# A change to a kernel

A Trainium2 kernel in raw Bass. Each change is traced through the code before it is run; then its result is given, and at the end why.

## The inputs

From the reference program:

~~~python
kernel_name = 'mk_gnn_ffn_d2_gnn_r32_024f51'
~~~

The reference program's inputs, by name, type and shape:

~~~text
x: float32 [3125, 256]
src: int32 [50000]
dst: int32 [50000]
edge_attr_32: float32 [50000, 32]
L0_gnn_We0: float32 [32, 64]
L0_gnn_be0: float32 [64]
L0_gnn_We1: float32 [32, 64]
L0_gnn_be1: float32 [64]
L0_gnn_Wo0: float32 [256]
L0_gnn_bo0: float32 []
L0_gnn_Wo1: float32 [256]
L0_gnn_bo1: float32 []
L0_gnn_Wg0: float32 [256, 256]
L0_gnn_as0: float32 [4, 64]
L0_gnn_ad0: float32 [4, 64]
L0_gnn_Wge0: float32 [64, 256]
L0_gnn_ae0: float32 [4, 64]
L0_gnn_bg0: float32 [256]
L0_gnn_Wg1: float32 [256, 256]
L0_gnn_as1: float32 [1, 256]
L0_gnn_ad1: float32 [1, 256]
L0_gnn_Wge1: float32 [64, 256]
L0_gnn_ae1: float32 [1, 256]
L0_gnn_bg1: float32 [256]
L0_ffn_gate_w: float32 [256, 8]
L0_ffn_gate_b: float32 [8]
L0_ffn_w1: float32 [8, 256, 1024]
L0_ffn_b1: float32 [8, 1024]
L0_ffn_w2: float32 [8, 1024, 256]
L0_ffn_b2: float32 [8, 256]
L1_gnn_lin_w: float32 [1, 256]
L1_gnn_lin_b: float32 [1]
L1_ffn_W_fx: float32 [256, 512]
L1_ffn_b_fx: float32 [512]
L1_ffn_W_x: float32 [256, 512]
L1_ffn_b_x: float32 [512]
L1_ffn_W_slice: float32 [64, 64]
L1_ffn_b_slice: float32 [64]
L1_ffn_W_q: float32 [64, 64]
L1_ffn_W_k: float32 [64, 64]
L1_ffn_W_v: float32 [64, 64]
L1_ffn_W_out: float32 [512, 256]
L1_ffn_b_out: float32 [256]
L1_ffn_temperature: float32 [1, 8, 1, 1]
~~~

## The kernel

This version passes the check below. Parts that the changes do not touch are left out, as marked.

~~~python
from contextlib import ExitStack
import concourse.bass as bass
from concourse import mybir
P = 128
N, E, D = 3125, 50000, 256
NB = -(-N // P)
NP = NB * P
# ... lines 8 to 14 stand in the diff
ROW = 260
BIG = 1.0e30
LN_EPS = 1e-5
SLOPE = 0.2
NE, CAP, SLOTS, FF = 8, -(-5 * N // (4 * 8)), 512, 1024
HOPS = 5
SH, SD, SG = 8, 64, 64
ALU = mybir.AluOpType
ACT = mybir.ActivationFunctionType
AX = mybir.AxisListType.X
F32, I32, F16, BF16 = mybir.dt.float32, mybir.dt.int32, mybir.dt.float16, mybir.dt.bfloat16
def after(count):
    return count + 1
class Linked:
    def __init__(self, eng, sem, base=0):
        self.eng, self.sem, self.base, self.n = eng, sem, base, 0
    def __call__(self, instruction):
        self.n += 1
        instruction.then_inc(self.sem, 1)
        self.eng.wait_ge(self.sem, after(self.base + self.n))
class Space:
    def __init__(self, nc, ctx, tag):
        self.nc, self.ctx, self.tag, self.sems, self.from_zero = nc, ctx, tag, [], []
        ctx.callback(self.close)
    def close(self):
        self.nc.clear_and_free_semaphores(self.sems + self.from_zero)
    def block(self):
        self.arm()
        self.nc.all_engine_barrier()
        return self.nc.Block()
    def arm(self):
        for sem in self.sems:
            self.nc.gpsimd.sem_inc(sem, 1)
    def sb(self, name, shape, dt=F32):
        return self.ctx.enter_context(self.nc.sbuf_tensor(f"{self.tag}_{name}", shape, dt))
    def ps(self, name, shape=(P, 512), dt=F32):
        return self.ctx.enter_context(self.nc.psum_tensor(f"{self.tag}_{name}", list(shape), dt))
    def sem(self, name):
        self.sems.append(self.nc.alloc_semaphore(f"{self.tag}_{name}"))
        return self.sems[-1]
    def pool_sem(self, name):
        self.from_zero.append(self.nc.alloc_semaphore(f"{self.tag}_{name}"))
        return self.from_zero[-1]
def at(ap, i):
    s = ap[:, bass.ds(i, 1)] if len(ap.shape) == 2 else ap[:, bass.ds(i, 1), :]
    return s if len(ap.shape) == 2 else s.rearrange("p a f -> p (a f)")
def across(row, width):
    return row.rearrange("(a n) -> a n", a=1).to_broadcast([P, width])
def constants(nc, g):
    with ExitStack() as ctx:
        s = Space(nc, ctx, "cst")
        zero = s.sb("zero", [P, 2048])
        made, filled = s.sem("made"), s.sem("filled")
# ... lines 68 to 95 left out
def graph_tables(nc, g, io):
    with ExitStack() as ctx:
        s = Space(nc, ctx, "grf")
        GRP = 8
        dst_i = s.sb("dst_i", [P, ET], I32)
        digit = s.sb("digit", [P, ET], I32)
# ... lines 102 to 109 left out
        loaded, linked, hot, used = s.sem("loaded"), s.sem("linked"), s.sem("hot"), s.sem("used")
        counted, summed, table, rooted = s.sem("counted"), s.sem("summed"), s.sem("table"), s.sem("rooted")
        have = s.sem("have")
        with s.block() as block:
            @block.sync
            def _(sp):
                sp.dma_start(dst_i[:, :], io["dst_cols"]).then_inc(loaded, 16)
                sp.dma_start(g.src_i[:, :], io["src_cols"]).then_inc(loaded, 16)
            @block.vector
            def _(dve):
# ... lines 120 to 129 left out
                with dve.Fori(0, ET // GRP) as i:
                    dve.wait_ge(used, after(i))
                    nc.vector.tensor_tensor(
                        oh_low[:, bass.ds((i % 2) * GRP, GRP), :], count16[:, :].unsqueeze(1).to_broadcast([P, GRP, P]),
                        low[:, bass.ds(i * GRP, GRP)].unsqueeze(2).to_broadcast([P, GRP, P]), ALU.is_equal)
                    nc.vector.tensor_tensor(
                        oh_high[:, bass.ds((i % 2) * GRP, GRP), :],
                        count16[:, 0:NB].unsqueeze(1).to_broadcast([P, GRP, NB]),
                        high[:, bass.ds(i * GRP, GRP)].unsqueeze(2).to_broadcast([P, GRP, NB]),
                        ALU.is_equal).then_inc(hot, 1)
# ... lines 140 to 171 left out
            def _(pe):
                pe.wait_ge(hot, after(1))
                nc.tensor.matmul(hist[:, 0:NB], zero16[:, :], oh_high[:, 0, :], start=True, stop=False,
                                 skip_group_check=True)
                with pe.Fori(0, ET // GRP) as i:
                    pe.wait_ge(hot, after(i + 1))
# ... lines 178 to 187 left out
def inverse_root(dve, link, out, var, root, half):
    link(dve.reciprocal(out, root))
    link(dve.tensor_tensor(half, out, out, ALU.mult))
    link(dve.tensor_tensor(half, half, var, ALU.mult))
    link(dve.tensor_scalar(half, half, -0.5, 1.5, ALU.mult, ALU.add))
    link(dve.tensor_tensor(out, out, half, ALU.mult))
class Norm:
    def __init__(self, s):
        self.stats, self.pair = s.sb("stats", [P, NB, 6]), s.sb("pair", [P, NB, 2])
        self.mean, self.var = s.sb("mean", [P, NB]), s.sb("var", [P, NB])
        self.root, self.half, self.rstd = (s.sb(n, [P, NB]) for n in ("root", "half", "rstd"))
        self.varied, self.rooted = s.sem("varied"), s.sem("rooted")
    def on_vector(self, dve, sem, x):
        with dve.Fori(0, NB) as b:
# ... lines 202 to 211 left out
        inverse_root(dve, link, self.rstd[:, :], self.var[:, :], self.root[:, :], self.half[:, :])
# ... lines 213 to 217 left out
def pairs(eng, body):
    with eng.Fori(0, NB // 2) as j:
# ... lines 220 to 222 left out
def project_nodes(nc, g, io, layer, x_in, normalise):
# ... lines 224 to 226 left out
    with ExitStack() as ctx:
# ... lines 228 to 248 left out
        with s.block() as block:
            @block.sync
            def _(sp):
# ... lines 252 to 257 left out
                def body(blocks):
                    if normalise:
                        for b, i, j in blocks:
                            sp.wait_ge(fed[i], after(j + 1))
                            sp.dma_start(g.x_norm[bass.ds(b * P, P), :], xs[i][:, :]).then_inc(kept[i], 16)
                    for b, i, j in blocks:
                        sp.wait_ge(m_read[i], after(j + 1))
                        sp.dma_start(g.hx_rows[bass.ds(b * P, P), :], full[i][:, :]).then_inc(stored[i], 16)
# ... lines 266 to 269 left out
                for i, turns in ((0, -(-NB // 2)), (1, NB // 2)):
                    sp.wait_ge(stored[i], after(16 * turns))
                    if normalise:
                        sp.wait_ge(kept[i], after(16 * turns))
# ... lines 274 to 339 left out
def edge_terms(s, g, io, banks):
    COLS = 8
    WIDE = COLS * P // 2
    HT = sum(HEADS)
# ... lines 344 to 346 left out
        return room[0:rows, used[0] - width:used[0]]
    ea = part(2 * COLS * P, ED).rearrange("f (i c) -> f i c", i=2)
    we, be = part(2 * PH, ED), part(1)
    wge, ae, v = part(D), part(D), part(HT)
    hid = [part(WIDE) for i in range(2)]
    terms = part(HT * ET).rearrange("p (h j) -> p h j", h=HT)
    up, down = banks[0:2], banks[2]
    wts, linked, ready, out_done = (s.sem(n) for n in ("e_wts", "e_linked", "e_ready", "e_out_done"))
    came = [s.sem(f"e_came{i}") for i in range(2)]
    upped, activated, downed, copied = (s.sem(n) for n in ("upped", "activated", "downed", "copied"))
    turns = ET // COLS
    def on_sync(sp):
        for n in range(2):
            lo, hi = n * PH, (n + 1) * PH
            sp.dma_start(we[:, lo:hi], io[f"L0_gnn_We{n}"]).then_inc(wts, 16)
            sp.dma_start(be[lo:hi, :], io[f"L0_gnn_be{n}"].rearrange("(p a) -> p a", a=1)).then_inc(wts, 16)
            sp.dma_start(wge[lo:hi, :], io[f"L0_gnn_Wge{n}"]).then_inc(wts, 16)
            sp.dma_start(ae[lo:hi, :], io[f"L0_gnn_ae{n}"].rearrange("h f -> (h f)").rearrange(
                "(a n) -> a n", a=1).to_broadcast([PH, D])).then_inc(wts, 16)
        def load(j, i):
            sp.dma_start(ea[:, i, :], io["edge_attr"][:, bass.ds(j * COLS, COLS), :].rearrange(
                "f j p -> f (j p)")).then_inc(came[i], 16)
        load(0, 0)
        load(1, 1)
        with sp.Fori(0, turns // 2 - 1) as j:
            sp.wait_ge(upped, after(4 * j + 2))
            load(2 * j + 2, 0)
            sp.wait_ge(upped, after(4 * j + 4))
            load(2 * j + 3, 1)
        sp.wait_ge(upped, after(2 * (turns - 2)))
        load(turns - 1, 0)
        sp.wait_ge(copied, after(turns))
        sp.dma_start(g.edge_terms, terms[:, :, :]).then_inc(out_done, 16)
        sp.wait_ge(out_done, after(16))
    def on_vector(dve):
        link = Linked(dve, linked)
        dve.wait_ge(wts, after(16 * 8))
        link(dve.memset(v[:, :], 0.0))
        link(dve.tensor_tensor(wge[:, :], wge[:, :], ae[:, :], ALU.mult))
        for n, lo in ((0, 0), (1, HEADS[0])):
            link(dve.tensor_reduce(v[n * PH:(n + 1) * PH, lo:lo + HEADS[n]],
                                   wge[n * PH:(n + 1) * PH, :].rearrange("p (h f) -> p h f", h=HEADS[n]),
                                   AX, ALU.add))
        dve.sem_inc(ready, 1)
        with dve.Fori(0, turns) as j:
            dve.wait_ge(downed, after(2 * j + 2))
            dve.tensor_copy(terms[:, :, bass.ds(j * COLS, COLS)],
                            down[:, 0:COLS * HT].rearrange("p (c h) -> p h c", h=HT)).then_inc(copied, 1)
    def on_scalar(act):
        with act.Fori(0, turns) as j:
            for i in range(2):
                act.wait_ge(upped, after(2 * j + i + 1))
                act.wait_ge(downed, after(2 * j + i))
# ... lines 400 to 423 stand in the diff
    return on_sync, on_vector, on_scalar, on_tensor, over
def gather_small(s, g, io):
    half = RING // 2
    ring = s.sb("ring", [P, RING, SW])
    ids = g.ids
    now = [s.sb(f"now{i}", [P, half], I32) for i in range(2)]
    came = [s.pool_sem(f"came{k}") for k in range(RING)]
    listed = s.pool_sem("listed")
    picked, taken, gate = (s.sem(n) for n in ("picked", "taken", "gate"))
    def on_pool(pool):
        def issue(j, i):
            pool.tensor_copy(now[i][:, :], ids[:, bass.ds(j * RING + i * half, half)]).then_inc(picked, 1)
            pool.wait_ge(picked, after(2 * j + i + 1))
            pool.sem_inc(gate, 1)
            for k in range(half):
                pool.indirect_dma_start(
                    out=ring[:, i * half + k, :], out_offset=None, in_=g.small,
                    in_offset=bass.IndirectOffsetOnAxis(ap=now[i][:, k:k + 1], axis=0)
                ).then_inc(came[i * half + k], 16)
        def take(j, i):
            for k in range(half):
                pool.wait_ge(came[i * half + k], 16 * (j + 1))
            pool.tensor_copy(g.per_edge[:, bass.ds(j * RING + i * half, half), :],
                             ring[:, i * half:(i + 1) * half, :]).then_inc(taken, 1)
            pool.wait_ge(taken, after(2 * j + i + 1))
        pool.dma_start(ids[:, :], io["src_rows"]).then_inc(listed, 16)
        pool.wait_ge(listed, 16)
        issue(0, 0)
        issue(0, 1)
        with pool.Fori(1, ET // RING) as j:
            for i in range(2):
                take(j - 1, i)
                issue(j, i)
        take(ET // RING - 1, 0)
        take(ET // RING - 1, 1)
    return on_pool
def counts_and_gather(nc, g, io, c_sems, blocks, first_part):
    lo, hi = blocks
    with ExitStack() as ctx:
        s = Space(nc, ctx, f"cnt{lo}")
        BANK = 512
        banks = [(c, min(BANK, NP - c)) for c in range(0, NP, BANK)]
        n_act = (len(banks) + 1) // 2
        n_dve = len(banks) // 2
        DEPTH = 3
        HALF = NP // 2
        src_f = s.sb("src_f", [P, ET])
        number = s.sb("number", [P, NP], F16)
        oh_src = s.sb("oh_src", [P, DEPTH, NP], F16)
        oh_dst = s.sb("oh_dst", [P, DEPTH, P], F16)
        count16 = s.sb("count16", [P, P], F16)
        zero16 = s.sb("zero16", [P, P], F16)
        acc = [s.ps(f"acc{i}") for i in range(len(banks))]
        numbered, linked, ready, diag = (s.sem(n) for n in ("numbered", "linked", "ready", "diag"))
        hot, used, summed, act_read, dve_read = c_sems
        gather_on_pool = gather_small(s, g, io)
        edges = edge_terms(s, g, io, acc) if first_part else None
        with s.block() as block:
# ... lines 482 to 490 left out
            def bounds(eng, b):
                return (eng.value_load(g.tiles[0:1, bass.ds(b, 1)], min_val=0, max_val=ET - 1),
                        eng.value_load(g.tiles[0:1, bass.ds(b + 1, 1)], min_val=0, max_val=ET - 1))
            @block.vector
            def _(dve):
# ... lines 496 to 500 left out
                link(dve.tensor_scalar(src_f[:, :], g.src_i[:, :], float(-HALF), None, ALU.add))
# ... lines 502 to 506 left out
                def step(t, b):
# ... lines 508 to 510 left out
                    dve.tensor_scalar(at(oh_src, (t + b) % DEPTH), number[:, :], at(src_f, t), None,
                                      ALU.is_equal).then_inc(hot, 1)
                def block_sums(b, more):
                    first, last = bounds(dve, b)
                    with dve.If(last > first):
                        with dve.Fori(first + 1, last + 1) as t:
# ... lines 517 to 520 left out
                    for n, (c, width) in enumerate(banks):
                        if n % 2:
                            dve.tensor_copy(g.counts[:, bass.ds(b, 1), c:c + width].rearrange("p a f -> p (a f)"),
                                            acc[n][:, 0:width]).then_inc(dve_read, 1)
                step(bounds(dve, lo)[0], lo)
                with dve.Fori(lo, hi - 1) as b:
# ... lines 527 to 534 left out
            def _(act):
# ... lines 536 to 539 left out
                with act.Fori(lo, hi) as b:
                    act.wait_ge(summed, after(b + 1))
                    for n, (c, width) in enumerate(banks):
                        if n % 2 == 0:
                            act.activation(g.counts[:, bass.ds(b, 1), c:c + width].rearrange("p a f -> p (a f)"),
                                           acc[n][:, 0:width], ACT.Copy).then_inc(act_read, 1)
            @block.tensor
            def _(pe):
# ... lines 548 to 551 left out
                with pe.Fori(lo, hi) as b:
                    first, last = bounds(pe, b)
# ... lines 554 to 560 left out
                    with pe.Fori(first, last + 1) as t:
                        pe.wait_ge(hot, after(t + b + 1))
                        for n, (c, width) in enumerate(banks):
                            mm = pe.matmul(acc[n][:, 0:width], at(oh_dst, (t + b) % DEPTH),
                                           oh_src[:, bass.ds((t + b) % DEPTH, 1), c:c + width].rearrange("p a f -> p (a f)"),
# ... lines 566 to 571 left out
def edge_weights(nc, g, io, layer):
# ... lines 573 to 575 left out
    with ExitStack() as ctx:
# ... lines 577 to 579 left out
        dsts = s.sb("dsts", [P, 2 * ET], I32)
        before, here, tail = dsts[:, 0:ET], dsts[:, ET:], dsts[:, :].bitcast(F32)
# ... lines 582 to 601 left out
        with s.block() as block:
# ... lines 603 to 618 left out
            def _(pool):
                pool.wait_ge(stored, after(16))
                for b in range(NB):
                    pool.indirect_dma_start(
                        out=ends[:, b, :], out_offset=None, in_=g.edge_scan,
                        in_offset=bass.IndirectOffsetOnAxis(ap=g.seg_end[:, b:b + 1], axis=0)).then_inc(gathered, 16)
                pool.wait_ge(node_done, after(1))
                for b in range(NB):
                    pool.indirect_dma_start(
                        out=g.edge_fill, out_offset=bass.IndirectOffsetOnAxis(ap=g.seg_start[:, b:b + 1], axis=0),
                        in_=fill[:, b, :], in_offset=None, bounds_check=EP - 1, oob_is_err=False).then_inc(scattered, 16)
# ... lines 630 to 681 left out
                link(dve.tensor_tensor(top[:, :, :], top[:, :, :], self_v[:, :, :], ALU.max))
                link(dve.tensor_tensor(top[:, :, :], top[:, :, :], g.node_d[:, :, 0:H], ALU.add))
                link(dve.scalar_tensor_tensor(fill[:, :, H:2 * H], top[:, :, :], SLOPE, top[:, :, :], ALU.mult, ALU.max))
                link(dve.tensor_copy(fill[:, :, 0:H], g.node_d[:, :, 0:H]))
                dve.sem_inc(node_done, 1)
                link(dve.tensor_tensor(self_v[:, :, :], self_v[:, :, :], g.node_d[:, :, 0:H], ALU.add))
                link(dve.scalar_tensor_tensor(self_v[:, :, :], self_v[:, :, :], SLOPE, self_v[:, :, :], ALU.mult, ALU.max))
                link(dve.tensor_tensor(self_v[:, :, :], self_v[:, :, :], fill[:, :, H:2 * H], ALU.subtract))
                dve.sem_inc(weighed, 1)
                dve.wait_ge(spread, after(16))
                for c in range(2 * H):
                    scan_sum(uh[:, 0, :], pe_all[:, :, c], 0.0)
                    link(dve.tensor_copy(rows[:, 0, c:c + 1], uh[:, 0, ET - 1:ET]))
                carries(2 * H, 2 * H)
                for c in range(2 * H):
                    scan_sum(pe_all[:, :, c], pe_all[:, :, c], carry[:, 0, c:c + 1])
                link(dve.tensor_tensor(uh, vh, pe_all[:, :, 0:H].rearrange("p j h -> p h j"), ALU.add))
                link(dve.scalar_tensor_tensor(u[:, :], u[:, :], SLOPE, u[:, :], ALU.mult, ALU.max))
                link(dve.tensor_tensor(uh, uh, pe_all[:, :, H:2 * H].rearrange("p j h -> p h j"), ALU.subtract))
                dve.sem_inc(weighed, 1)
                for i, (c, n) in enumerate(chunks):
                    for h in range(H):
                        k = i * H + h
                        dve.wait_ge(turned_cols, after(k + 1))
                        dve.tensor_copy(g.w_cols[:, c:c + n, h], cols_ps[k % 2][:, 0:n]).then_inc(copied_cols, 1)
            @block.scalar
            def _(act):
                act.wait_ge(weighed, after(1))
                act.activation(g.w_self[:, :, 0:H], self_v[:, :, :], ACT.Exp).then_inc(exp_done, 1)
                act.wait_ge(weighed, after(2))
                act.activation(v[:, :].rearrange("p (j h) -> p h j", h=H), uh, ACT.Exp).then_inc(exp_done, 1)
            @block.tensor
            def _(pe):
                for n in range(2):
                    pe.wait_ge(summed_up, after(n + 1))
                    for k in range(4):
                        mm = pe.transpose(turn_ps[0:2 * H, k * P:(k + 1) * P], rows[:, k, :], g.ident[:, :])
                    mm.then_inc(transposed, 1)
                    pe.wait_ge(chained, after(n + 1))
                    for k in range(2):
                        mm = pe.transpose(back_ps[:, k * 2 * H:(k + 1) * 2 * H], chain[:, k, 0:P],
                                          g.ident[0:2 * H, 0:2 * H])
                    mm.then_inc(returned, 1)
                for i, (c, n) in enumerate(chunks):
                    pe.wait_ge(w_loaded[i], after(16))
                    for h in range(H):
                        k = i * H + h
                        if k >= 2:
                            pe.wait_ge(copied_cols, after(k - 1))
                        pe.transpose(cols_ps[k % 2][:, 0:n], by_tile[i][:, h:P * H:H],
                                     g.ident[0:n, 0:n]).then_inc(turned_cols, 1)
def aggregate(nc, g, io, layer, out_dram):
# ... lines 734 to 744 stand in the diff
        y, inv = s.sb("y", [P, R]), s.sb("inv", [P, H])
        bias = s.sb("bias", [P, D])
        zero = s.sb("zero", [P, P])
        acc = s.ps("acc", (P, 2, 512))
        yh = y[:, :].rearrange("p (h f) -> p h f", h=H)
        came = [s.pool_sem(f"came{k}") for k in range(RING)]
        picked, gate, in_order, freed, summed, read, loaded, finished, stored, consts, linked = (
            s.sem(n) for n in ("picked", "gate", "in_order", "freed", "summed", "read", "loaded", "finished", "stored",
                               "consts", "linked"))
        hot, used = ([s.sem(f"{n}{k}") for k in range(2)] for n in ("hot", "used"))
        residuals = [g.x_norm] if layer == 0 else [g.x_mid, g.x_norm, io["x"]]
        n_loads = 1 + len(residuals)
        n_links = 4 + len(residuals) + (layer == 0)
        def bounds(eng, b):
            return (eng.value_load(g.tile_pairs[0:1, bass.ds(b, 1)], min_val=0, max_val=ET // 2 - 1),
                    eng.value_load(g.tile_pairs[0:1, bass.ds(b + 1, 1)], min_val=0, max_val=ET // 2 - 1))
# ... lines 761 to 777 stand in the diff
                    for k in range(RING):
                        act.wait_ge(came[k], 16 * (j + 1))
                        act.sem_inc(in_order, 1)
            @block.sync
            def _(sp):
                sp.dma_start(bias[:, :], across(io[f"L0_gnn_bg{layer}"], D)).then_inc(consts, 16)
                with sp.Fori(0, NB) as b:
                    sp.wait_ge(finished, after(b))
                    sp.dma_start(own[:, :], g.hx_rows[bass.ds(b * P, P), :]).then_inc(loaded, 16)
                    for n, src in enumerate(residuals):
                        sp.dma_start(res[:, n, :], src[bass.ds(b * P, P), :]).then_inc(loaded, 16)
                    sp.wait_ge(finished, after(b + 1))
                    sp.dma_start(out_dram[bass.ds(b * P, P), :], y[:, 0:D]).then_inc(stored, 16)
                sp.wait_ge(stored, after(16 * NB))
# ... lines 792 to 798 stand in the diff
                    for k in range(2):
                        tile = 2 * p + k
                        dve.wait_ge(in_order, after(tile + 1))
                        dve.wait_ge(used[k], after(p + b))
                        row = ring[:, bass.ds(tile % RING, 1), 0:R].rearrange("p a (h f) -> p (a h) f", h=H)
                        weighted = dve.tensor_tensor(
                            msg[:, bass.ds((p + b) % 2 * 2 + k, 1), :].rearrange("p a (h f) -> p (a h) f", h=H), row,
                            g.w_cols[:, bass.ds(tile, 1), 0:H].rearrange("p a h -> p (a h)").unsqueeze(2)
                            .to_broadcast([P, H, F + 1]), ALU.mult)
                        if frees and k:
                            weighted.then_inc(freed, 1)
                        dve.wait_ge(used[k], after(p + b + 1))
                        dve.tensor_scalar(oh[k][:, :], g.count[:, :], at(g.dst_f, tile), at(g.minus_base, b),
                                          ALU.subtract, ALU.is_equal).then_inc(hot[k], 1)
# ... lines 813 to 818 stand in the diff
                                step(p, b, frees=True)
                        step(last, b)
                    if more:
                        step(last, b + 1)
                    link = Linked(dve, linked, 1 + n_links * b)
                    dve.wait_ge(loaded, after(16 * n_loads * (b + 1)))
                    base = res[:, 0, :]
                    link(dve.tensor_tensor(base, base, bias[:, :], ALU.add))
                    for n in range(1, len(residuals)):
                        link(dve.tensor_tensor(base, base, res[:, n, :], ALU.add))
                    dve.wait_ge(summed, after(b + 1))
                    dve.wait_ge(stored, after(16 * b))
                    for h in range(H):
                        cols = slice(h * (F + 1), (h + 1) * (F + 1))
                        looped = dve.scalar_tensor_tensor(
                            yh[:, h, :], own[:, cols], g.w_self[:, bass.ds(b, 1), h:h + 1].rearrange("p a f -> p (a f)"),
                            acc[:, bass.ds(b % 2, 1), cols].rearrange("p a f -> p (a f)"), ALU.mult, ALU.add)
                    link(looped)
                    dve.sem_inc(read, 1)
                    link(dve.reciprocal(inv[:, :], yh[:, :, F]))
                    link(dve.tensor_tensor(own[:, 0:D].rearrange("p (h f) -> p h f", h=H), yh[:, :, 0:F],
                                           inv[:, :].unsqueeze(2).to_broadcast([P, H, F]), ALU.mult))
                    link(dve.tensor_tensor(y[:, 0:D], own[:, 0:D], base, ALU.add))
                    if layer == 0:
                        link(dve.tensor_scalar(y[:, 0:D], y[:, 0:D], 0.0, None, ALU.max))
                    dve.sem_inc(finished, 1)
                step(0, 0)
                with dve.Fori(0, NB - 1) as b:
                    sum_block(b, True)
                sum_block(NB - 1, False)
            @block.tensor
            def _(pe):
                for k in range(2):
                    pe.sem_inc(used[k], 1)
                pe.wait_ge(linked, after(1))
                with pe.Fori(0, NB) as b:
                    first, last = bounds(pe, b)
                    pe.wait_ge(read, after(b))
                    sums = at(acc, b % 2)
                    pe.matmul(sums[:, 0:1], zero[:, :], zero[:, 0:1], start=True, stop=False, skip_group_check=True)
                    with pe.Fori(first, last + 1) as p:
                        for k in range(2):
                            pe.wait_ge(hot[k], after(p + b + 1))
                            pe.matmul(sums[:, 0:R], oh[k][:, :], at(msg, (p + b) % 2 * 2 + k), start=False, stop=False,
                                      skip_group_check=True).then_inc(used[k], 1)
                    pe.matmul(sums[:, 0:1], zero[:, :], zero[:, 0:1], start=False, stop=True,
                              skip_group_check=True).then_inc(summed, 1)
def route(nc, g, io):
    with ExitStack() as ctx:
        s = Space(nc, ctx, "rte")
        x = s.sb("x", [P, NB, D])
        gw, gb = s.sb("gw", [P, 2, NE]), s.sb("gb", [P, NE])
        xs = [s.sb(f"xs{i}", [P, D]) for i in range(2)]
        xt = [s.sb(f"xt{i}", [P, 2, P]) for i in range(2)]
        cube = lambda n: s.sb(n, [P, NB, NE])
        logits, hot, number, work, before = (cube(n) for n in ("logits", "hot", "number", "work", "before"))
# ... lines 875 to 887 left out
        with s.block() as block:
# ... lines 889 to 894 left out
            def _(pool):
# ... lines 896 to 898 left out
                for b in range(NB):
                    pool.indirect_dma_start(
                        out=g.expert_in, out_offset=bass.IndirectOffsetOnAxis(ap=g.slot_in[:, b:b + 1], axis=0),
                        in_=x[:, b, :], in_offset=None, bounds_check=NE * SLOTS - 1, oob_is_err=False).then_inc(sent, 16)
                pool.wait_ge(sent, 16 * NB)
            @block.vector
            def _(dve):
# ... lines 906 to 924 left out
                link(dve.tensor_tensor(hot[:, :, :], logits[:, :, :], wide(top), ALU.is_lt))
                link(dve.scalar_tensor_tensor(hot[:, :, :], hot[:, :, :], float(NE), number[:, :, :], ALU.mult, ALU.add))
                link(dve.tensor_reduce(choice[:, :], hot[:, :, :], AX, ALU.min))
                link(dve.tensor_tensor(hot[:, :, :], number[:, :, :], wide(choice), ALU.is_equal))
# ... lines 929 to 940 left out
                link(dve.tensor_tensor(before[:, :, :], before[:, :, :], hot[:, :, :], ALU.mult))
# ... lines 942 to 969 left out
            def _(pe):
# ... lines 971 to 987 left out
                pe.matmul(sums[:, 0:W], g.tri_upto[:, :], flat(hot), start=True, stop=True)
                pe.matmul(sums[:, 256:256 + W], g.ones[:, :], flat(hot), start=True, stop=True).then_inc(cumulated, 1)
def experts(nc, g, io):
    KF = FF // P
    Q = SLOTS // P
    with ExitStack() as ctx:
# ... lines 994 to 999 left out
        hid = [s.sb(f"hid{i}", [P, SLOTS]) for i in range(2)]
        y = s.sb("y", [P, Q, D])
        up = [s.ps(f"up{i}") for i in range(2)]
        turned = [s.ps(f"turned{i}") for i in range(2)]
        down = [s.ps(f"down{q}") for q in range(Q)]
# ... lines 1005 to 1014 left out
        one = lambda ap, e: ap[bass.ds(e, 1)].rearrange("a p k f -> (a p) k f")
        def by_parity(eng, body):
            with eng.Fori(0, NE // 2) as j:
                body(2 * j, 0, j)
                body(2 * j + 1, 1, j)
        with s.block() as block:
            @block.sync
            def _(sp):
                sp.dma_start(b1[:, :, :], io["L0_ffn_b1"].rearrange("e (p c) -> p e c", p=P)).then_inc(b_in, 16)
                sp.wait_ge(b_in, after(16))
                def body(e, i, j):
# ... lines 1026 to 1032 left out
                    sp.dma_start(b2[:, :], b2_d[bass.ds(e, 1), :].to_broadcast([P, D])).then_inc(b_in, 16)
                by_parity(sp, body)
            @block.gpsimd
            def _(pool):
                with pool.Fori(0, NE) as e:
# ... lines 1038 to 1042 left out
            def _(dve):
                with dve.Fori(0, NE) as e:
                    dve.wait_ge(b_in, after(16 * (e + 2)))
                    dve.wait_ge(y_left, after(e))
                    for q in range(Q):
                        dve.wait_ge(d_chunk, after(KF * (e + 1)))
                        dve.tensor_tensor(y[:, q, :], down[q][:, 0:D], b2[:, :], ALU.add).then_inc(d_read, 1)
            @block.scalar
            def _(act):
                act.wait_ge(b_in, after(16))
                with act.Fori(0, NE) as e:
# ... lines 1054 to 1057 left out
                    for c in range(KF):
# ... lines 1059 to 1063 left out
                        act.activation(hid[c % 2][:, :], up[c % 2][:, :], ACT.Relu,
                                       bias=b1[:, bass.ds(e, 1), c:c + 1].rearrange("p a f -> p (a f)")).then_inc(act_done, 1)
            @block.tensor
            def _(pe):
                pe.sem_inc(u_done, KF)
                def body(e, i, j):
# ... lines 1070 to 1074 left out
                    def first(c):
                        pe.wait_ge(act_done, after(KF * e + c - 1 if c >= 2 else KF * e))
                        for k in range(2):
                            mm = pe.matmul(up[c % 2][:, :], w1[i][:, k, c:FF:KF], xt[:, k, :], start=(k == 0), stop=(k == 1))
# ... lines 1079 to 1081 left out
                    first(0)
                    for c in range(KF):
                        if c + 1 < KF:
                            first(c + 1)
# ... lines 1086 to 1089 left out
                        for q in range(Q):
                            mm = pe.matmul(down[q][:, 0:D], hid[c % 2][:, q * P:(q + 1) * P], w2[:, c, :],
# ... lines 1092 to 1094 left out
def combine(nc, g, io):
    PART = 5
    parts = NB // PART
    MAX32 = 3.4028234663852886e38
    with ExitStack() as ctx:
# ... lines 1100 to 1104 left out
        came_by = [s.pool_sem(f"came{c}") for c in range(parts)]
        view = lambda d, c: d.rearrange("(b p) d -> p b d", p=P)[:, c * PART:(c + 1) * PART, :]
        with s.block() as block:
# ... lines 1108 to 1122 left out
            def _(pool):
                for c in range(parts):
                    if c >= 2:
                        pool.wait_ge(done, after(c - 1))
                    for b in range(PART):
                        col = c * PART + b
                        pool.indirect_dma_start(
                            out=y[c % 2][:, b, :], out_offset=None, in_=g.expert_out,
                            in_offset=bass.IndirectOffsetOnAxis(ap=g.slot_out[:, col:col + 1], axis=0)
                        ).then_inc(came_by[c], 16)
            @block.vector
            def _(dve):
# ... lines 1135 to 1138 left out
                for c in range(parts):
# ... lines 1140 to 1146 left out
                    link(dve.copy_predicated(flat(zc), flat(mask).bitcast(I32), flat(yc)))
                    for n, (limit, op) in enumerate(((MAX32, ALU.is_gt), (-MAX32, ALU.is_lt))):
                        link(dve.tensor_scalar(mask[:, :, :], yc[:, :, :], limit, None, op))
                        for b in range(PART):
                            link(dve.copy_predicated(zc[:, b, :], mask[:, b, :].bitcast(I32), edge[:, n, :]))
# ... lines 1152 to 1154 left out
class Gate:
    def __init__(self, s):
# ... lines 1157 to 1159 left out
        self.dot, self.gate = s.sb("dot", [P, 2]), s.sb("gate", [P, 2])
# ... lines 1161 to 1167 left out
    def on_vector(self, dve, link, i, turn, dis, acc_out, acc_in):
# ... lines 1169 to 1178 left out
        dve.wait_ge(self.gated[i], after(turn + 1))
        link(dve.scalar_tensor_tensor(acc_out, self.h[:, :], self.gate[:, i:i + 1], acc_in, ALU.mult, ALU.add))
        dve.sem_inc(self.added[i], 1)
    def on_scalar(self, act, i, turn):
        act.wait_ge(self.dotted[i], after(turn + 1))
        act.activation(self.gate[:, i:i + 1], self.dot[:, i:i + 1], ACT.Sigmoid,
                       bias=self.bias[:, 0:1]).then_inc(self.gated[i], 1)
TURNS = (-(-NB // 2), NB // 2)
def hop_parts(g, parity, b):
    return g.hop_parts[bass.ds(parity * NP + b * P, P), :]
def hops_start(nc, g, io):
    with ExitStack() as ctx:
# ... lines 1191 to 1193 left out
        norm, gate = Norm(s), Gate(s)
        loaded, bn = s.sem("loaded"), s.sem("bn")
        kept, saved = ([s.sem(f"{n}{i}") for i in range(2)] for n in ("kept", "saved"))
        with s.block() as block:
            @block.sync
            def _(sp):
                sp.dma_start(x[:, :, :], g.x_moe.rearrange("(b p) d -> p b d", p=P)).then_inc(loaded, 16)
                gate.load(sp, io)
                def body(blocks):
                    for b, i, j in blocks:
                        sp.wait_ge(gate.split[i], after(j + 1))
                        sp.dma_start(hop_parts(g, 0, b), gate.parts[i][:, :, :].rearrange("p n d -> p (n d)")
                                     ).then_inc(kept[i], 16)
                        sp.wait_ge(gate.added[i], after(j + 1))
                        sp.dma_start(g.x_gcn[bass.ds(b * P, P), :], acc[i][:, :]).then_inc(saved[i], 16)
# ... lines 1209 to 1213 left out
            def _(dve):
                dve.wait_ge(loaded, after(16))
                norm.on_vector(dve, bn, x)
                dve.wait_ge(gate.given, after(32))
                def body(blocks):
                    for b, i, j in blocks:
                        link = Linked(dve, gate.linked, (Gate.LINKS + 1) * b)
                        dve.wait_ge(kept[i], after(16 * j))
                        dve.wait_ge(saved[i], after(16 * j))
                        link(norm.block(dve, gate.h[:, :], x, b))
                        gate.on_vector(dve, link, i, j, at(g.dis, b), acc[i][:, :], at(x, b))
                pairs(dve, body)
            @block.scalar
            def _(act):
                norm.on_scalar(act)
                act.wait_ge(gate.given, after(32))
                pairs(act, lambda blocks: [gate.on_scalar(act, i, j) for b, i, j in blocks])
def hops(nc, g, io):
    CHUNK = 5
    with ExitStack() as ctx:
# ... lines 1234 to 1236 left out
        gate = Gate(s)
        wide, narrow = ([s.ps(f"{n}{i}") for i in range(2)] for n in ("wide", "narrow"))
        here, passed = [s.sem(f"here{c}") for c in range(NB // CHUNK)], s.sem("passed")
        kept, saved, came, summed, read = ([s.sem(f"{n}{i}") for i in range(2)] for n in (
            "kept", "saved", "came", "summed", "read"))
        with s.block() as block:
            @block.sync
            def _(sp):
                gate.load(sp, io)
                with sp.Fori(0, HOPS) as k:
# ... lines 1247 to 1251 left out
                    for c in range(NB // CHUNK):
                        sp.dma_start(hs[:, c * CHUNK:(c + 1) * CHUNK, :],
                                     g.hop_parts[bass.ds((k % 2) * NP + c * CHUNK * P, CHUNK * P), :].rearrange(
                                         "(b p) d -> p b d", p=P)).then_inc(here[c], 16)
                    def body(blocks):
                        for b, i, j in blocks:
                            turn = k * TURNS[i] + j
                            sp.wait_ge(saved[i], after(16 * turn))
                            sp.dma_start(acc[i][:, :], g.x_gcn[bass.ds(b * P, P), :]).then_inc(came[i], 16)
                        for b, i, j in blocks:
                            turn = k * TURNS[i] + j
                            sp.wait_ge(gate.split[i], after(turn + 1))
                            sp.dma_start(hop_parts(g, (k + 1) % 2, b),
                                         gate.parts[i][:, :, :].rearrange("p n d -> p (n d)")).then_inc(kept[i], 16)
                            sp.wait_ge(gate.added[i], after(turn + 1))
                            sp.dma_start(g.x_gcn[bass.ds(b * P, P), :], acc[i][:, :]).then_inc(saved[i], 16)
# ... lines 1268 to 1272 left out
            def _(dve):
                dve.wait_ge(gate.given, after(32))
                with dve.Fori(0, HOPS) as k:
                    def body(blocks):
                        for b, i, j in blocks:
                            turn = k * TURNS[i] + j
                            link = Linked(dve, gate.linked, (Gate.LINKS + 3) * (k * NB + b))
                            dis = at(g.dis, b)
                            dve.wait_ge(summed[i], after(turn + 1))
                            link(dve.tensor_scalar(gate.h[:, :], narrow[i][:, 0:D], dis, None, ALU.mult))
                            for n in (1, 0):
                                link(dve.scalar_tensor_tensor(gate.h[:, :], wide[i][:, n * D:(n + 1) * D], dis,
                                                              gate.h[:, :], ALU.mult, ALU.add))
                            dve.sem_inc(read[i], 1)
                            dve.wait_ge(kept[i], after(16 * turn))
                            dve.wait_ge(came[i], after(16 * (turn + 1)))
                            gate.on_vector(dve, link, i, turn, dis, acc[i][:, :], acc[i][:, :])
                    pairs(dve, body)
            @block.scalar
            def _(act):
                act.wait_ge(gate.given, after(32))
                with act.Fori(0, HOPS) as k:
                    pairs(act, lambda blocks: [gate.on_scalar(act, i, k * TURNS[i] + j) for b, i, j in blocks])
            @block.tensor
            def _(pe):
                with pe.Fori(0, HOPS) as k:
                    def body(blocks):
                        for b, i, j in blocks:
                            pe.wait_ge(read[i], after(k * TURNS[i] + j))
                            for t in range(NB):
                                if t % CHUNK == 0:
                                    pe.wait_ge(here[t // CHUNK], after(16 * (k + 1)))
                                count = g.counts[:, t, bass.ds(b * P, P)]
# ... lines 1306 to 1310 left out
def slice_weights(nc, g, a, io):
    HW = SH * SD
    with ExitStack() as ctx:
# ... lines 1314 to 1318 left out
        turn = [s.ps(f"turn{k}") for k in range(2)]
        both = [s.ps(f"both{o}") for o in range(2)]
        bias_ps = s.ps("bias_ps")
        loaded, linked, turned, copied, ready, folded = (
            s.sem(n) for n in ("loaded", "linked", "turned", "copied", "ready", "folded"))
        nm = lambda n: io[f"L1_ffn_{n}"]
        with s.block() as block:
# ... lines 1326 to 1340 left out
            def _(dve):
# ... lines 1342 to 1350 left out
                for k in range(2):
                    link(dve.tensor_copy(wxt[:, k, :, :].rearrange("p m n -> p (m n)"), turn[k][:, :]))
                dve.sem_inc(copied, 1)
# ... lines 1354 to 1366 left out
            def _(pe):
                pe.wait_ge(loaded, after(16 * 7))
                for k in range(2):
                    for m in range(4):
                        mm = pe.transpose(turn[k][:, m * P:(m + 1) * P], wx[:, k, m * P:(m + 1) * P], g.ident[:, :])
# ... lines 1372 to 1375 left out
                pe.wait_ge(copied, after(1))
                for o in range(2):
                    half = slice(o * SD, (o + 1) * SD)
                    for k in range(2):
                        for m in range(4):
                            c = (k * 4 + m) * SG
                            mm = pe.matmul(both[o][:, c:c + SG], wxt[half, k, m, :], wsl[half, :], start=True, stop=True)
# ... lines 1383 to 1588 left out
def slice_output(nc, g, a, io, out):
    with ExitStack() as ctx:
        s = Space(nc, ctx, "out")
        now = [s.sb(f"now{i}", [P, SH * SG]) for i in range(2)]
# ... lines 1593 to 1596 left out
        copied, done, made, stored = ([s.sem(f"{n}{i}") for i in range(2)] for n in ("copied", "done", "made", "stored"))
        with s.block() as block:
            @block.sync
            def _(sp):
                sp.dma_start(bias[:, :], across(io["L1_ffn_b_out"], D)).then_inc(loaded, 16)
                def body(blocks):
                    for b, i, j in blocks:
                        sp.wait_ge(made[i], after(j + 1))
                        sp.dma_start(out[bass.ds(b * P, P), :], y[i][:, :]).then_inc(stored[i], 16)
# ... lines 1606 to 1609 left out
            def _(act):
                def body(blocks):
                    for b, i, j in blocks:
                        act.wait_ge(done[i], after(j))
                        act.activation(now[i][:, :], at(a.swt, b), ACT.Copy).then_inc(copied[i], 1)
                pairs(act, body)
            @block.tensor
            def _(pe):
                def body(blocks):
                    for b, i, j in blocks:
                        pe.wait_ge(copied[i], after(j + 1))
                        pe.wait_ge(made[i], after(j))
                        for m in range(4):
                            mm = pe.matmul(acc[i][:, 0:D], now[i][:, m * P:(m + 1) * P], a.v2[:, m, :], start=(m == 0),
# ... lines 1624 to 1637 left out
def main_program(nc, io, out):
    with ExitStack() as whole:
# ... lines 1640 to 1643 left out
        g.hx_rows, g.small = dram("hx_rows", [NP, ROW]), dram("small", [NP, SW])
# ... lines 1645 to 1651 left out
        g.slot_in, g.slot_out = g.sb("slot_in", [P, NB], I32), g.sb("slot_out", [P, NB], I32)
        constants(nc, g)
        with ExitStack() as counted:
            g.counts = counted.enter_context(nc.sbuf_tensor("counts", [P, NB, NP], F16))
            with ExitStack() as graph:
                sb = lambda n, shape, dt=F32: graph.enter_context(nc.sbuf_tensor(n, shape, dt))
                g.src_i, g.dst_f = sb("src_i", [P, ET], I32), sb("dst_f", [P, ET])
                g.indeg, g.inv_deg, g.has, g.minus_base = (sb(n, [P, NB]) for n in ("indeg", "inv_deg", "has", "minus_base"))
                g.seg_start, g.seg_end = sb("seg_start", [P, NB], I32), sb("seg_end", [P, NB], I32)
                g.tiles, g.tile_pairs = sb("tiles", [P, NB + 1], I32), sb("tile_pairs", [P, NB + 1], I32)
# ... lines 1662 to 1665 left out
                c_sems = [c_space.sem(n) for n in ("hot", "used", "summed", "act_read", "dve_read")]
                c_space.arm()
                for layer, target in enumerate((g.x_mid, g.x_gnn)):
                    if layer:
                        project_nodes(nc, g, io, layer, g.x_mid, False)
                    with ExitStack() as held:
                        room = held.enter_context(nc.sbuf_tensor(f"room{layer}", [P, max(ET * (SW + 1), ET * SW + 2 * NB * SW, RING * ROW)], F32))
                        g.per_edge = room[:, 0:ET * SW].rearrange("p (j c) -> p j c", c=SW)
                        g.ids = room[:, ET * SW:ET * (SW + 1)].bitcast(I32)
                        g.spare = room[:, ET * SW:ET * SW + 2 * NB * SW].rearrange("p (n b c) -> p n b c", n=2, c=SW)
                        g.ring = room[:, 0:RING * ROW].rearrange("p (k c) -> p k c", c=ROW)
                        counts_and_gather(nc, g, io, c_sems, ((0, SPLIT), (SPLIT, NB))[layer], layer == 0)
# ... lines 1678 to 1694 left out
def kernel(**inputs):
# ... lines 1696 to 1700 left out
    x, src, dst, ea = a.pop("x"), a.pop("src"), a.pop("dst"), a.pop("edge_attr_32")
    src, dst, ea = pad(src, EP, NP - 1), pad(dst, EP, NP - 1), pad(ea, EP)
    arrays = {
# ... lines 1704 to 1707 left out
        "edge_attr": ea.reshape(P, ET, ED).transpose(2, 1, 0),
# ... lines 1709 to 1718 left out
~~~

## The check

Each version is built for the chip and then run in the instruction-level simulator with its race detector on. The run must end, and the outputs must be finite and agree with the reference within bounds. A version can fail by a data race, a semaphore race, a deadlock, NaN or inf, wrong values, a read of memory that it has not written, or a refusal by the build. The simulator fills memory that was never written with NaN and refuses most reads of bytes that still belong to an earlier tile.

## Change 1, to the kernel above

~~~diff
--- before.py
+++ after.py
@@ -8,7 +8,7 @@
 RING = 14
 ET = -(-(-(-E // P)) // RING) * RING
 EP = ET * P
-SPLIT = 4
+SPLIT = 6
 ED, PH = 32, 64
 HEADS = (4, 1)
 SW = 8
@@ -400,24 +400,33 @@
                 act.activation(hid[i], up[i][:, :], ACT.Relu, bias=be[:, 0:1]).then_inc(activated, 1)
     def on_tensor(pe):
         pe.wait_ge(ready, after(1))
+        def hidden(j, i, nth, k, first=False):
+            if k == 0:
+                pe.wait_ge(came[i], after(16 * nth))
+            if not first:
+                pe.wait_ge(activated, after(2 * j - 1 + k))
+            pe.matmul(up[k][:, :], we[:, :], ea[:, i, k * WIDE:(k + 1) * WIDE], start=True,
+                      stop=True).then_inc(upped, 1)
+        def outcome(j, k):
+            if k == 0:
+                pe.wait_ge(copied, after(j))
+            pe.wait_ge(activated, after(2 * j + k + 1))
+            for c in range(COLS // 2):
+                col = (k * (COLS // 2) + c) * HT
+                mm = pe.matmul(down[:, col:col + HT], hid[k][:, c * P:(c + 1) * P], v[:, :],
+                               start=True, stop=True)
+            mm.then_inc(downed, 1)
         def turn(j, i, nth):
-            pe.wait_ge(came[i], after(16 * nth))
-            pe.wait_ge(activated, after(2 * j))
             for k in range(2):
-                pe.matmul(up[k][:, :], we[:, :], ea[:, i, k * WIDE:(k + 1) * WIDE], start=True,
-                          stop=True).then_inc(upped, 1)
-            pe.wait_ge(copied, after(j))
-            for k in range(2):
-                pe.wait_ge(activated, after(2 * j + k + 1))
-                for c in range(COLS // 2):
-                    col = (k * (COLS // 2) + c) * HT
-                    mm = pe.matmul(down[:, col:col + HT], hid[k][:, c * P:(c + 1) * P], v[:, :],
-                                   start=True, stop=True)
-                mm.then_inc(downed, 1)
+                outcome(j - 1, k)
+                hidden(j, i, nth, k)
+        for k in range(2):
+            hidden(0, 0, 1, k, first=True)
         with pe.Fori(0, turns // 2) as j:
-            turn(2 * j, 0, j + 1)
             turn(2 * j + 1, 1, j + 1)
-        turn(turns - 1, 0, turns // 2 + 1)
+            turn(2 * j + 2, 0, j + 2)
+        for k in range(2):
+            outcome(turns - 1, k)
         pe.wait_ge(copied, after(turns))
     def over(eng):
         eng.wait_ge(out_done, after(16))
@@ -734,11 +743,10 @@
     H = HEADS[layer]
     F = D // H
     R = H * (F + 1)
-    half = RING // 2
     with ExitStack() as ctx:
         s = Space(nc, ctx, f"agg{layer}")
         ring = g.ring
-        now = [s.sb(f"now{i}", [P, half], I32) for i in range(2)]
+        now = [s.sb(f"now{i}", [P, RING], I32) for i in range(2)]
         oh = [s.sb(f"oh{k}", [P, P]) for k in range(2)]
         msg = s.sb("msg", [P, 4, R])
         own, res = s.sb("own", [P, ROW]), s.sb("res", [P, 3, D])
@@ -761,17 +769,19 @@
         with s.block() as block:
             @block.gpsimd
             def _(pool):
-                with pool.Fori(0, ET // RING) as j:
+                with pool.Fori(0, ET // (2 * RING)) as j:
                     for i in range(2):
-                        pool.wait_ge(freed, after(j * half + -(-(i + 1) * half // 2)))
-                        pool.tensor_copy(now[i][:, :], g.src_i[:, bass.ds(j * RING + i * half, half)]).then_inc(picked, 1)
+                        pool.tensor_copy(now[i][:, :], g.src_i[:, bass.ds((2 * j + i) * RING, RING)]).then_inc(picked, 1)
                         pool.wait_ge(picked, after(2 * j + i + 1))
                         pool.sem_inc(gate, 1)
-                        for k in range(half):
-                            pool.indirect_dma_start(
-                                out=ring[:, i * half + k, :], out_offset=None, in_=g.hx_rows,
-                                in_offset=bass.IndirectOffsetOnAxis(ap=now[i][:, k:k + 1], axis=0)
-                            ).then_inc(came[i * half + k], 16)
+                        for q in range(RING // 2):
+                            pool.wait_ge(freed, after((2 * j + i) * (RING // 2) + q + 1))
+                            pool.sem_inc(gate, 1)
+                            for k in (2 * q, 2 * q + 1):
+                                pool.indirect_dma_start(
+                                    out=ring[:, k, :], out_offset=None, in_=g.hx_rows,
+                                    in_offset=bass.IndirectOffsetOnAxis(ap=now[i][:, k:k + 1], axis=0)
+                                ).then_inc(came[k], 16)
             @block.scalar
             def _(act):
                 with act.Fori(0, ET // RING) as j:
@@ -792,7 +802,7 @@
             @block.vector
             def _(dve):
                 dve.memset(zero[:, :], 0.0).then_inc(linked, 1)
-                dve.sem_inc(freed, half)
+                dve.sem_inc(freed, RING // 2)
                 dve.sem_inc(read, 1)
                 dve.wait_ge(consts, after(16))
                 def step(p, b, frees=False):
@@ -813,6 +823,7 @@
                 def sum_block(b, more):
                     first, last = bounds(dve, b)
                     with dve.If(last > first):
+                        dve.wait_ge(hot[1], after(first + b + 1))
                         dve.sem_inc(freed, 1)
                         with dve.If(last > first + 1):
                             with dve.Fori(first + 1, last) as p:
~~~

### Trace

1. The diff in order.
   - `SPLIT` 4 → 6: block ranges of `counts_and_gather`, (0,6) and (6,25).
   - `on_tensor` in `edge_terms`: `turn` is split into `hidden` and `outcome` and skewed by one turn. It touches PSUM `up[0]`, `up[1]`, `down`, buffers `ea`, `hid`, and semaphores `came`, `upped`, `activated`, `downed`, `copied`.
   - `aggregate`: `half` is removed and `now` grows to [P, 14].
   - Pool loop: 14 trips of two full ring rounds, with a `freed` wait for each pair of slots and extra `gate` increments.
   - DVE: the initial `freed` credit is `RING // 2`, the same 7 as before.
   - DVE `sum_block`: new `dve.wait_ge(hot[1], after(first + b + 1))` before `sem_inc(freed, 1)`.

2. Constants. ceil(50000/128) = 391, rounded to a multiple of 14 gives ET = 392 and 28 ring rounds. NB = 25. turns = 392/8 = 49, turns // 2 = 24. `arm` adds 1 to each ordinary semaphore and `after` adds 1 to each threshold, so counts below are without that base.

3. `SPLIT`. Does anything carried over the two calls assume 4? `c_sems` persists, and PE waits `hot` at `t + b + 1`. After blocks 0..5 the steps number tiles[6] + 5 + 1 = tiles[6] + 6. The second call starts with `step(bounds(dve, lo)[0], lo)`, t = tiles[6], b = 6, the step whose wait is tiles[6] + 7, one more than that total. `summed` is waited at b + 1 with a global b. Lines 554 to 560 and 508 to 510 are left out; the printed counters are global and agree for any split.

4. `edge_terms`, PE order. Prologue: `hidden(0,0,1,0)` waits `came[0]` 16 and writes `up[0]`; k = 1 writes `up[1]`; `upped` = 2. Trip j = 0: `turn(1,1,1)` runs outcome(0,0), hidden(1,0), outcome(0,1), hidden(1,1); then `turn(2,0,2)`. Last trip j = 23: turn 47 with i = 1, nth 24, then turn 48 with i = 0, nth 25. The epilogue does outcome(48). Hidden covers 0..48 and outcome 0..48, each once. Tile 2j+2 is the (j+2)th load of buffer 0, so nth agrees.

5. Does the skew deadlock against ACT? ACT for (j, i) waits `upped` 2j+i+1 and `downed` 2j+i. (0,0) needs upped 1, downed 0: runs. (0,1) needs downed 1, from outcome(0,0), which needs activated 1: met. hidden(1,0) needs activated 2·1−1+0 = 1: met. outcome(0,1) needs activated 2, given by (0,1): met. hidden(1,1) needs activated 2. At turn 20: outcome(19,0) needs activated 39 and copied 19. (19,0) needed downed 38, from outcome(18,1). copied 19 is the copy of turn 18, which needs downed 38. All lie earlier in PE order. Last: outcome(48,0) needs copied 48, activated 97; outcome(48,1) needs 98, and act (48,1) needs downed 97. No cycle.

6. Buffer and bank reuse there. `up[k]` is rewritten by hidden(j,k) after activated 2j−1+k, exactly the number of activation (j−1,k), so ACT has finished that bank. The PSUM page of the Trainium skill makes two engines in one bank × quadrant an error, so this is the needed guard. `down` is rewritten by outcome(j,0) only after `copied` j. DVE reads it at downed 2j+2, and no PE write to it comes before the next `copied` wait. `hid[k]` is overwritten at downed 2j+k, at or past outcome(j−1,k), number 2j−1+k.

7. `ea` reuse. SP reloads buffer 0 at upped 4j+2, which is hidden(2j,1) in the new order too, and buffer 1 at 4j+4. The final load waits 94, after hidden(46,1). Does SP starve PE? hidden(2,0) needs load 2, issued at upped 2, present from the prologue. Closed. `we` and `v` stand behind `ready`, as the function opens with that wait.

8. `aggregate` ring credit. For round r = 2j+i, pair q, the Pool waits `freed` at 7r+q+1. With the credit of 7 this means pair 7(r−1)+q has been freed, whose tiles 14(r−1)+2q and +1 sit in slots 2q, 2q+1, the ones written. r = 0: thresholds 1..7, met by the credit. r = 1, q = 0: 8, after pair 0. r = 27, q = 6: 196, that is 189 pairs. DVE can free 195 (all but the last), so the last wait is met.

9. Is the increment for the boundary pair early? Its `step` runs without `frees`, then `sem_inc(freed, 1)` comes later. A bare sequencer increment does not mark the engine's completion, the PSUM page warns. The new wait asks `hot[1]` for first+b+1. Step (p,b) raises `hot[1]` to p+b+1: step(0,0) gives 1 = 0+0+1; entering block b the last step was (first,b). The `hot` instruction follows both `weighted` reads of that pair in DVE's strict FIFO, so the ring reads precede the increment. It also keeps this increment from overtaking the attached increment of pair first−1. The awaited increment is from already issued instructions whose `used` waits depend on PE, so no self-wait.

10. `now[i]` is overwritten before any `freed` wait of the new round. Can a DMA of round r−2 still be reading its indices? The preceding Pool wait is round r−1, q = 6: freed 7(r−1)+7 = 7r, so pairs through 7(r−1)−1 are freed. That is every tile of rounds 0..r−2. Each was read after `in_order`, which ACT raises after the full `came[k]` count. For r = 2: freed 14 means pairs 0..6, all of round 0. So those DMAs are complete. Closed by the last wait of the preceding round.

11. `came[k]`: one DMA per slot per round; ACT waits 16·(j+1), final 448 at j = 27. The next DMA on a slot follows its release, so two never share the count in flight. `in_order` reaches 392. `gate` has no printed waiter; it merely carries the waits.

12. Progress: can finer credits block? The Pool blocks on pair q only while DVE holds it. DVE needs tile+1 of `in_order`, and ACT counts slots in the same order as the Pool fills them. A boundary pair held over `sum_block` blocks only its own slots and later ones, while DVE's next work needs the following pairs, already loadable. An empty block merely repeats the pair.

13. Shapes: `src_i` slice ends at 27·14+14 = 392. `now[i][:, k:k+1]`, k ≤ 13, is within 14 columns and written by the copy behind `picked`. Growth is 56 bytes per partition, so no space sum. No printed use of `half` remains in `aggregate`.

14. Weighing. No fault is found. The riskiest new access is the copy into `now[i]` without a direct wait; it is closed by `pool.wait_ge(freed, after((2 * j + i) * (RING // 2) + q + 1))` at q = 6 of the preceding round. Next is the early `freed` increment, closed by the `hot[1]` wait. The forecast is a pass; the residual risk lies in the left-out counting lines and the detector's view of the longer chains.

Verdict before the run: it passes the check (chance of passing: 85 in 100).

### Result

The version passed the check.

## Why change 1 passed

A near version failed with a data race:

~~~text
RaceCondition: Single-core race (core 0)
WRITE(room0) without proper synchronization with prior op READ(room0) which is DVE instruction #654, but this WRITE is only synchronized with DVE instructions through #652. The current op is SDMA packets on SWDGE queue 0 (qPoolDynamic) engines 0,1,2,3,4,5,6,7,8,9,10,11,12,13,14,15 (#457 on engine 0).
Prior Instruction I-2407 : DVE TensorTensor wait:S[agg0_used0]>=1 out=[dt.float32@agg0_msg_set:[[1040, 128], [1, 260]]] in=[dt.float32@room0_set:[[3640, 128], [1, 260]], dt.float32@w_cols0_set:[[1568, 128], [1, 4], [0, 65]]] op=AluOpType.mult 
[cut]
~~~

From that version to this one:

~~~diff
--- before.py
+++ after.py
@@ -824,4 +824,5 @@
                     first, last = bounds(dve, b)
                     with dve.If(last > first):
+                        dve.wait_ge(hot[1], after(first + b + 1))
                         dve.sem_inc(freed, 1)
                         with dve.If(last > first + 1):
~~~

Finer credits made the boundary pair the weak place. Pair `first` is read by a `step` without `frees`, so its credit is the bare `dve.sem_inc(freed, 1)` in `sum_block`. The PSUM page states the rule: a sequencer instruction waits only for dispatch of earlier ones, so its increment is no completion signal.

The near version lacks only `dve.wait_ge(hot[1], after(first + b + 1))`. Its message names a SWDGE write to `room0` against DVE's TensorTensor read, with `wait:S[agg0_used0]>=1`. That fits `step(0, 0)`, k = 0, whose `used` threshold is `after(0)` = 1. The Pool's first refill waits for 8 credits: 7 initial and this bare one. The write is ordered only through DVE #652, the read is #654.

The added wait needs `hot[1]` at `first + b + 1`, raised by the last instruction of step (first, b). Both ring reads stand ahead of it in DVE's FIFO.

Before the change the same bare increment stood there, but the first refill of slots 0 to 6 needed 11, four DVE credits. Pair 0 was likely covered by later credits attached to `weighted`.

On a chip. No chip run of this version is shown, and a pass in the simulator leaves that open.

The trace in hindsight. The forecast was right. Step 9 decided it: it singled out the bare `sem_inc(freed, 1)`, gave the dispatch-versus-completion rule, and closed it with the `hot[1]` count, 1 for `step(0, 0)`. The near version's race confirms that this wait is what closes it.

Recounted: credits 8 for the first refill and 196 for the last, against 7 + 195 available; `copied` 19 and `downed` 38 at turn 20; `came` 448. Step 14 ranked the copy into `now[i]` above the early increment; the near version shows the latter as the live risk. Step 3 rests partly on left-out lines 508 to 510 and 554 to 560. The pass settles, for the simulator, the doubts about longer chains and left-out counting.

To carry over. When a change makes a buffer's release finer, check each credit given by a standalone `sem_inc` behind a read: it needs a wait that covers the last read, as on a semaphore raised by a compute instruction at or after it, or an explicit drain, because later attached credits may no longer cover it.
